# A change to a kernel

A Trainium2 kernel in raw Bass. Each change is traced through the code before it is run; then its result is given, and at the end why.

## The inputs

From the reference program:

~~~python
kernel_name = 'mk_gnn_ffn_d1_gnn_r8_933d51'
~~~

The reference program's inputs, by name, type and shape:

~~~text
x: float32 [1250, 512]
src: int32 [20000]
dst: int32 [20000]
L0_gnn_W_self: float32 [512, 512]
L0_gnn_W_neigh: float32 [512, 512]
L0_gnn_b: float32 [512]
L0_ffn_w_gate: float32 [1408, 512]
L0_ffn_w_up: float32 [1408, 512]
L0_ffn_w_down: float32 [512, 1408]
~~~

## The kernel

This version passes the check below. Parts that the changes do not touch are left out, as marked.

~~~python
from contextlib import ExitStack
import concourse.bass as bass
from concourse import mybir
F32 = mybir.dt.float32
F32R = mybir.dt.float32r
BF16 = mybir.dt.bfloat16
U16 = mybir.dt.uint16
I32 = mybir.dt.int32
ALU = mybir.AluOpType
ACT = mybir.ActivationFunctionType
P = 128
WIN = 40
# ... lines 13 to 15 left out
Q_EPS = 1e-5
SLOPE = 0.01
def gnn_ffn(nc, x, src, dst, w_self, w_neigh, bias, w_gate, w_up, w_down, out):
    N, D = x.shape
    E = src.shape[0]
    F = w_gate.shape[0]
    TP = 125
    NT = N // TP
    KD = D // P
    NF = F // P
    NC = -(-E // P)
    NCP = 160
    EPD = E // N
    STEP = P // EPD
    LEAD = (WIN - STEP) // 2
    NB = -(-N // WIN)
    assert (N, D, E, F) == (TP * NT, 512, EPD * N, 1408) and NC == 157 and WIN % STEP == 0
# ... lines 33 to 40 stand in the diff
    base = 17408
# ... lines 42 to 49 stand in the diff
    assert base <= 229368, base
    used = {"small": 0}
    def place(name, shape, dt, region, offset=0):
        return nc.alloc_sbuf_tensor_at(name, shape, dt, offset=at[region] + offset)
    def small(name, shape, dt):
        width = {F32: 4, F32R: 4, I32: 4, BF16: 2, U16: 2}[dt]
        for n in shape[1:]:
# ... lines 57 to 63 stand in the diff
    tq_d = place("tq_d", [P, KD, F], BF16, "tq_d")
# ... lines 65 to 75 stand in the diff
    assert RW == D and MAGS * RW * 4 <= HOT * NT * WIN * 2 + 96
    y_hi = place("y_hi", [TP, NT, D], F32R, "y")
    y_lo = place("y_lo", [TP, NT, D], F32R, "y", NT * D * 4)
# ... lines 79 to 85 stand in the diff
    h_lo = place("h_lo", [P, h_slots, CW], F32R, "y", h_slots * CW * 4)
    g_acc = place("g_acc", [P, 2, CW], F32, "y", 8 * CW * 4)
    u_acc = place("u_acc", [P, 2, CW], F32, "y", 10 * CW * 4)
    sg = place("sg", [P, 2, CW], F32, "y", 12 * CW * 4)
    hh = place("hh", [P, 2, CW], F32, "y", 14 * CW * 4)
    t_gu = place("t_gu", [P, 2, 2, D], F32R, "a")
    t_d = place("t_d", [P, 2, D], F32R, "a", 16 * D)
# ... lines 93 to 99 stand in the diff
    ones_r = small("ones_r", [P, 2], F32R)
    eps = small("eps", [P, 1], F32)
    iota = small("iota", [P, 512], U16)
    win0 = small("win0", [P, NCP], F32)
    dst_f = small("dst_f", [P, NCP], F32)
    src_hi = small("src_hi", [P, NCP], F32)
    src_lo = small("src_lo", [P, NCP], F32)
    key = small("key", [P, NCP], F32)
# ... lines 108 to 114 stand in the diff
    thr = small("thr", [P, 132], F32)
    bn = small("bn", [P, NT, 6], F32)
    mv = small("mv", [P, NT, 2], F32)
    sd = small("sd", [P, NT], F32)
    rs = small("rs", [P, NT], F32)
    rdeg = small("rdeg", [P, NT], F32)
# ... lines 121 to 123 left out
    mv1 = small("mv1", [P, NT, 2], F32)
    sd1 = small("sd1", [P, NT], F32)
    rs1 = small("rs1", [P, NT], F32)
# ... lines 127 to 133 stand in the diff
        bank = [ctx.enter_context(nc.psum_tensor(f"bank{i}", [P, 512], F32)) for i in range(8)]
        def bf(i):
            return bank[i][:, :].bitcast(BF16)
        def sem(name):
            return ctx.enter_context(nc.semaphore(name))
        const_done = sem("const_done")
# ... lines 140 to 142 left out
        w_neigh_in = sem("w_neigh_in")
        w_self_in = sem("w_self_in")
        bias_in = sem("bias_in")
        raw_in = [sem(f"raw_in{i}") for i in range(RAWS)]
        out_done = sem("out_done")
        prep = sem("prep")
# ... lines 149 to 156 left out
        y_ready = sem("y_ready")
        z_ready = sem("z_ready")
        yhi_done = sem("yhi_done")
        ylo_done = sem("ylo_done")
        z_out = sem("z_out")
        z_done = sem("z_done")
        src_wide = sem("src_wide")
        hot_made = sem("hot_made")
        hot_used = sem("hot_used")
        block_done = sem("block_done")
# ... lines 167 to 172 stand in the diff
        def chunks_in(slot):
            def upto(s):
# ... lines 175 to 184 left out
        loads = []
# ... lines 186 to 195 left out
        job_load = [(l, i) for l, (_, n) in enumerate(loads) for i in range(n)]
        JOBS = len(job_load)
        load_end = [sum(n for _, n in loads[:l + 1]) for l in range(len(loads))]
# ... lines 199 to 204 left out
        def raw_of(j):
            l, i = job_load[j]
            return raw[:, l % RAWS, i * P:(i + 1) * P]
# ... lines 208 to 214 stand in the diff
                return max(0, min(JOBS1, -(-JOBS1 * (s - lag + 1) // (SLOTS - 16))))
            return range(upto(slot - 1), upto(slot))
        GB, GC = 50, 32
        GK, GQ = N // GB, NCP // GC
        gen_hot = sem("gen_hot")
        gen_used = sem("gen_used")
        gen_out = sem("gen_out")
        gen_sum = sem("gen_sum")
        gen_taken = sem("gen_taken")
        deg_rows = sem("deg_rows")
        deg_row_out = sem("deg_row_out")
        deg_ready = sem("deg_ready")
        rdeg_done = sem("rdeg_done")
        n_ready = sem("n_ready")
        hsum = sem("hsum")
        leaky = sem("leaky")
        squares = sem("squares")
# ... lines 232 to 235 left out
        root1 = sem("root1")
        rstd1 = sem("rstd1")
# ... lines 238 to 249 stand in the diff
        NU = len(UNITS)
        assert NU == 3 * NF and CT[2][1] * TQ <= CW + CT[2][0] * TQ
        unit = {fc: u for u, fc in enumerate(UNITS)}
# ... lines 253 to 269 left out
        for n in range(NU + LAG):
# ... lines 271 to 275 left out
            for u in FINAL:
                if n == (u + LAG + 1 if u < NU - 3 else NU + LAG - 1):
                    for t in range(*CT[UNITS[u][1]]):
# ... lines 279 to 285 stand in the diff
                added[p] = len(added) + 1
        out_of = {t: v for v in FINAL for t in range(*CT[UNITS[v][1]])}
# ... lines 288 to 323 left out
        def nodes_of(u):
            a, b = CT[UNITS[u][1]]
            return slice(a * TQ, b * TQ)
# ... lines 327 to 417 stand in the diff
            def load_x(g):
                a, b = LN_GROUPS[g]
                rows = x[a * TP:b * TP, :].rearrange("(t p) d -> p t d", p=TP)
# ... lines 421 to 427 stand in the diff
                n = E // P - P
                sp.dma_start(e_i[0:n, 2 * i + 1, :], v[P * P:(P + n) * P].rearrange("(c e) -> c e", e=P)).then_inc(edges_in, 16)
# ... lines 430 to 436 stand in the diff
            for l, (w, n) in enumerate(loads):
                if l >= RAWS:
                    sp.wait_ge(ternary, load_end[l - RAWS])
                sp.dma_start(raw[:, l % RAWS, 0:n * P], w).then_inc(raw_in[l % RAWS], 16)
            for t, what in pieces:
                if what == "O":
                    if by_act(t, what):
                        sp.wait_ge(d_added, added[t, what])
# ... lines 445 to 450 left out
        def _(pool):
# ... lines 452 to 455 left out
            for m in (ident, ident_b):
                nc.gpsimd.affine_select(out=m[:], in_=m[:], compare_op=ALU.is_equal, fill=0.0, base=0,
                                        pattern=[[-1, P]], channel_multiplier=1).then_inc(const_done, 1)
            nc.gpsimd.iota(win0[:], pattern=[[STEP, NCP]], base=-LEAD, channel_multiplier=0,
                           allow_small_or_imprecise_dtypes=True).then_inc(const_done, 1)
            nc.gpsimd.iota(iota[:], pattern=[[1, 512]], base=0, channel_multiplier=0,
                           allow_small_or_imprecise_dtypes=True).then_inc(const_done, 1)
            nc.gpsimd.iota(blk0[:], pattern=[[GB, GK]], base=0, channel_multiplier=0,
# ... lines 464 to 489 stand in the diff
                    w = width(u)
                    pool.wait_ge(silu_done, u + 1)
# ... lines 492 to 494 left out
                    nc.gpsimd.tensor_tensor(hh[:, u % 2, 0:w], sg[:, u % 2, 0:w], u_acc[:, u % 2, 0:w], ALU.mult).then_inc(h_done, 1)
# ... lines 496 to 509 left out
        def _(act):
# ... lines 511 to 520 left out
            def batches_in(slot):
                cs = chunks_in(slot + 3)
                return [c // SB for c in cs if c % SB == 0]
            def abs_of(j):
                l, i = job_load[j]
                act.wait_ge(raw_in[l % RAWS], 16 * (l // RAWS + 1))
                if i == 0 and l >= MAGS:
                    act.wait_ge(ternary, load_end[l - MAGS])
# ... lines 529 to 535 stand in the diff
                    act.wait_ge(prep, 6)
                for b in batches_in(slot):
                    spread_src(b)
                if slot == 0:
# ... lines 540 to 542 left out
                    nc.scalar.activation(xnT[:, 0, 0:KD * TP], bank[3][:, 0:KD * TP], ACT.Copy).then_inc(xnT_done, 1)
# ... lines 544 to 546 left out
                if slot == 11:
                    layernorm_root(LN_GROUPS[3], stats, mv, sd, root)
# ... lines 549 to 557 stand in the diff
                if slot < SLOTS:
                    for j in jobs_in(slot, 6):
                        abs_of(j)
                    for k in blocks_ending(slot):
                        act.wait_ge(block_done, k + 1)
                        n = min(WIN, N - k * WIN)
                        nc.scalar.activation(
# ... lines 565 to 573 stand in the diff
            def normalize1(t):
                act.wait_ge(rstd1, 2 * t + 2)
                if t >= 2:
                    act.wait_ge(x1n_T, t - 1)
                nc.scalar.activation(xn[0:TP, t % 2, :], x_sb[:, t, :], ACT.Identity, bias=shift[0:TP, t:t + 1],
# ... lines 579 to 585 stand in the diff
            def ternary_out(f, down):
                act.wait_ge(t_ready, turn_T["T", f, down] + 1)
                if f >= 2:
                    act.wait_ge(piece_ready, index[last_of[f - 2], "D0" if down else "U3"] + 1)
                if not down:
                    nc.scalar.activation(t_gu[:, f % 2, :, :].rearrange("p a d -> p (a d)"), bf(7)[:, 0:2 * D],
                                         ACT.Sign).then_inc(t_done, 1)
                else:
                    nc.scalar.activation(t_d[:, f % 2, :], bf(7)[:, 0:D], ACT.Sign).then_inc(t_done, 1)
            for n in range(NT):
                if n == NT - 1:
                    act.wait_ge(n_ready, NT)
                    ternary_out(0, 0)
                act.wait_ge(leaky, n + 1)
                if n >= 1:
                    act.wait_ge(squares, n)
                nc.scalar.activation(bank[3][0:TP, :], z[:, n, :], ACT.Square, accum_out=ss[0:TP, n:n + 1]).then_inc(squares, 1)
                act.wait_ge(squares, n + 1)
# ... lines 604 to 609 left out
                else:
                    if n >= 3:
# ... lines 612 to 619 stand in the diff
                nc.scalar.activation(to, bank_of(u, what)[:, 0:width(u)], ACT.Copy, scale=nscale[:, j:j + 1]).then_inc(act_took, 1)
# ... lines 621 to 674 left out
        def _(dve):
            steps = [0]
            def link(ins):
                steps[0] += 1
                ins.then_inc(prep, 1)
                dve.wait_ge(prep, steps[0])
# ... lines 681 to 692 left out
            def reciprocals(i):
                a, b = LN_GROUPS[i]
                dve.wait_ge(root, i + 1)
# ... lines 696 to 705 stand in the diff
            reciprocals(0)
            normalize(0)
            dve.wait_ge(edges_in, 96)
            nc.vector.tensor_copy(e_f[:], e_i[:]).then_inc(prep, 1)
# ... lines 710 to 723 left out
            link(nc.vector.scalar_tensor_tensor(out=tmp[:], in0=key[:], scalar=1.0, in1=win0[:], op0=ALU.add, op1=ALU.mult))
            link(nc.vector.tensor_scalar(key[:], tmp[:], 1.0, None, ALU.subtract))
# ... lines 726 to 734 stand in the diff
                    statistics(LN_GROUPS[2])
# ... lines 736 to 749 left out
                if slot < SLOTS:
                    for c in chunks_in(slot + 1):
# ... lines 752 to 756 left out
                        if c >= HOT:
                            dve.wait_ge(hot_used, c - HOT + 1)
                        nc.vector.tensor_scalar(hot_dst[:, c % HOT, :], iota[:, 0:NT * WIN], key[:, c:c + 1], None,
# ... lines 760 to 777 stand in the diff
                nc.vector.scalar_tensor_tensor(out=z[:, t, :], in0=z[:, t, :], scalar=SLOPE, in1=z[:, t, :],
                                               op0=ALU.mult, op1=ALU.max).then_inc(leaky, 1)
            def residual(t, between=None):
# ... lines 781 to 783 left out
                nc.vector.reciprocal(inv[0:TP, t:t + 1], nrm[0:TP, t:t + 1]).then_inc(inv_done, 1)
# ... lines 785 to 793 left out
            def shift1(t):
                dve.wait_ge(root1, t + 1)
                nc.vector.reciprocal(rs1[0:TP, t:t + 1], sd1[0:TP, t:t + 1]).then_inc(rstd1, 1)
                dve.wait_ge(rstd1, 2 * t + 1)
                nc.vector.scalar_tensor_tensor(out=shift[0:TP, t:t + 1], in0=mv1[0:TP, t, 0:1], scalar=-1.0, in1=rs1[0:TP, t:t + 1],
                                               op0=ALU.mult, op1=ALU.mult).then_inc(rstd1, 1)
            def x1_low(t):
                dve.wait_ge(xhi_done, t + 1)
                nc.vector.tensor_tensor(x1_lo[:, t, 0:KD * TQ], x1_bank(t)[:, 0:KD * TQ],
                                        x1_hi[:, t, :, :].rearrange("p k s -> p (k s)").bitcast(F32),
                                        ALU.subtract).then_inc(xlo_done, 1)
            for n in range(NT):
                neighbour_sum(n)
                if n >= 1:
                    residual(n - 1, between=n)
                else:
                    leak(n)
                if n >= 2:
                    shift1(n - 2)
                if n >= 4:
# ... lines 814 to 819 stand in the diff
                w, k, j = width(u), int(what[1]), job_of(u, what)
                to = {"G": g_acc[:, u % 2, 0:w], "U": u_acc[:, u % 2, 0:w], "D": acc[:, k, nodes_of(u)]}[what[0]]
                dve.wait_ge(piece_ready, index[u, what] + 1)
# ... lines 823 to 840 left out
            for n in range(NU + LAG):
# ... lines 842 to 862 left out
                for t, what in pieces:
                    if what == "O" and n == turn_of[t, what] and not by_act(t, what):
                        dve.wait_ge(piece_ready, index[t, what] + 1)
                        nc.vector.tensor_tensor(x_sb[:, t, :], bank_of(t, what)[0:TP, :], x_sb[:, t, :],
                                                ALU.add).then_inc(dve_took, 1)
        @block.tensor
        def _(pe):
            def transpose_xn(t, ready, to, done, n=TP):
                pe.wait_ge(ready, t + 1)
# ... lines 872 to 877 stand in the diff
                for k, d0, w0, n in parts:
                    if c == first_chunk[k] and k >= 3:
                        pe.wait_ge(block_out, k - 2)
                    last = nc.tensor.matmul(
# ... lines 882 to 884 left out
                        start=c == first_chunk[k], stop=c == last_chunk[k], skip_group_check=True)
                    if c == last_chunk[k]:
# ... lines 887 to 893 stand in the diff
                if i == 0:
                    pe.wait_ge(xnT_done, t + 1)
# ... lines 896 to 906 stand in the diff
                    pe.wait_ge(prep, 2)
                    for e, (rows, col) in enumerate(((P, 0), (32, P), (P, NCP), (32, NCP + P))):
                        last = nc.tensor.transpose(bank[5][:, col:col + rows], e_f[0:rows, e, :], ident[0:rows, 0:rows])
                    last.then_inc(edges_T, 1)
                if slot == 5:
# ... lines 912 to 928 stand in the diff
                            last = nc.tensor.transpose(bf(7)[:, a * D + k * P:a * D + (k + 1) * P],
                                                       tq_gu[:, a * NF + f, k * P:(k + 1) * P], ident_b[:])
                else:
# ... lines 932 to 966 stand in the diff
                if through7[i - 1][0] == "T":
                    pe.wait_ge(t_done, turn_T[through7[i - 1]] + 1)
                else:
                    pe.wait_ge(xlo_done, through7[i - 1][1] + 1)
# ... lines 971 to 974 left out
            for i, (u, what) in enumerate(pieces):
                if i >= len(RING):
# ... lines 977 to 984 stand in the diff
                    for o in range(1, KD):
                        if by_act(v, f"D{o}"):
                            pe.wait_ge(d_added, added[v, f"D{o}"])
                    for k in range(KD):
                        last = nc.tensor.transpose(bank_of(u, what)[0:TP, k * P:(k + 1) * P], acc[:, k, u * TQ:u * TQ + TP], ident[:])
                    last.then_inc(piece_ready, 1)
# ... lines 991 to 1032 left out
~~~

## The check

Each version is built for the chip and then run in the instruction-level simulator with its race detector on. The run must end, and the outputs must be finite and agree with the reference within bounds. A version can fail by a data race, a semaphore race, a deadlock, NaN or inf, wrong values, a read of memory that it has not written, or a refusal by the build. The simulator fills memory that was never written with NaN and refuses most reads of bytes that still belong to an earlier tile.

## Change 1, to the kernel above

~~~diff
--- before.py
+++ after.py
@@ -33,8 +33,9 @@
     HOT = 5
     RW = 4 * P
     RAWS = 4
-    ROW = [(0, 418), (418, 416), (834, 416)]
-    ROW_BANK = [2, 3, 1]
+    DEG = [(0, 3), (3, 6), (6, NT)]
+    DEG_SLOT = [36, 57]
+    DEG_COL = 500
     TQ = 126
     CT = [(0, 3), (3, 6), (6, NT)]
     CW = 512
@@ -42,8 +43,8 @@
     at = {}
     for name, size in (
         ("x", NT * D * 4), ("tq_gu", 2 * NF * D * 2), ("tq_d", KD * F * 2), ("xz", NT * D * 4), ("raw", RAWS * RW * 4),
-        ("w", KD * 2 * D * 4), ("hot", HOT * NT * WIN * 2 + 96), ("y", 2 * NT * D * 4), ("a", NT * N * 4),
-        ("xn", 2 * D * 4), ("small", 12288),
+        ("w_n", KD * D * 4), ("hot", HOT * NT * WIN * 2 + 96), ("w_s", KD * D * 4), ("y", 2 * NT * D * 4), ("a", NT * N * 4),
+        ("xn", 2 * D * 4), ("small", 13184),
     ):
         at[name] = base
         base += -(-size // 32) * 32
@@ -57,7 +58,7 @@
             width *= n
         o = used["small"]
         used["small"] = o + -(-width // 32) * 32
-        assert used["small"] <= 12288, 0
+        assert used["small"] <= 13184, 0
         return place(name, shape, dt, "small", o)
     x_sb = place("x_sb", [TP, NT, D], F32, "x")
     tq_gu = place("tq_gu", [P, 2 * NF, D], BF16, "tq_gu")
@@ -65,11 +66,11 @@
     xnT = place("xnT", [P, NT, D], F32, "xz")
     z = place("z", [TP, NT, D], F32, "xz")
     raw = place("raw", [P, RAWS, RW], F32, "raw")
-    w_sb = place("w_sb", [P, KD, 2 * D], F32, "w")
+    w_n = place("w_n", [P, KD, D], F32, "w_n")
+    w_s = place("w_s", [P, KD, D], F32, "w_s")
     hot_dst = place("hot_dst", [P, HOT, NT * WIN], BF16, "hot")
     SB, SBS = 8, 3
     hot_src = place("hot_src", [P, SBS, SB, P], BF16, "tq_d")
-    deg_row = place("deg_row", [2, N], F32, "w")
     MAGS = 2
     mag_early = place("mag_early", [P, MAGS, RW], F32, "y", (2 * NT - MAGS) * D * 4)
     mag_late = place("mag_late", [P, MAGS, RW], F32, "hot")
@@ -79,7 +80,7 @@
     a_t = place("a_t", [TP, NT, N], F32R, "a")
     e_i = place("e_i", [P, 4, P], I32, "a")
     e_f = place("e_f", [P, 4, P], F32, "a", 4 * P * 4)
-    x1_hi = place("x1_hi", [P, NT, KD, TQ], F32R, "w")
+    x1_hi = place("x1_hi", [P, NT, KD, TQ], F32R, "w_n")
     x1_lo = place("x1_lo", [P, NT, KD * P], F32R, "xz")
     h_slots = 4
     h_hi = place("h_hi", [P, h_slots, CW], F32R, "y")
@@ -93,7 +94,8 @@
     acc = place("acc", [P, KD, NT * TQ], F32, "a", 24 * D)
     d_one = place("d_one", [P, 3, 2, CW], F32, "a", 32512)
     assert 24 * D + KD * NT * TQ * 4 <= 32512 and 32512 + 6 * CW * 4 <= NT * N * 4
-    assert 16 * CW * 4 <= at["a"] - at["y"] and NT * KD * TQ * 4 <= at["y"] - at["w"]
+    assert 16 * CW * 4 <= at["a"] - at["y"] and NT * KD * TQ * 4 <= at["y"] - at["w_n"]
+    assert 4 * KD * TQ * 4 <= at["hot"] - at["w_n"] and 6 * KD * TQ * 4 <= at["w_s"] - at["w_n"]
     ident = small("ident", [P, P], F32)
     ident_b = small("ident_b", [P, P], BF16)
     ones = small("ones", [P, P], F32)
@@ -108,7 +110,6 @@
     tmp = small("tmp", [P, NCP], F32)
     inside = small("inside", [P, 1], F32)
     flag = small("flag", [P, 1], I32)
-    good = small("good", [P, 1], F32)
     bias_b = small("bias_b", [P, D], F32)
     absum = small("absum", [P, 132], F32)
     nscale = small("nscale", [P, 132], F32)
@@ -127,7 +128,7 @@
     shift = small("shift", [P, NT], F32)
     hot_gen = place("hot_gen", [P, NT * 50], BF16, "hot")
     src_gen = place("src_gen", [P, P], BF16, "hot", 1024)
-    deg_sum = small("deg_sum", [P, NT], F32)
+    deg_row = small("deg_row", [2, DEG_COL], F32)
     blk0 = small("blk0", [P, 25], F32)
     xn = place("xn", [TQ, 2, D], F32, "xn")
     with ExitStack() as ctx:
@@ -167,6 +168,7 @@
         block_out = sem("block_out")
         abs_done = sem("abs_done")
         scales = sem("scales")
+        nscales = sem("nscales")
         ternary = sem("ternary")
         SLOTS = 8 * NT
         FIRST = 6
@@ -208,7 +210,10 @@
         def mag_of(j):
             l, i = job_load[j]
             return (mag_early if l < LOADS1 else mag_late)[:, l % MAGS, i * P:(i + 1) * P]
-        LOADS1 = 2 * NF + 3
+        Z1 = list(range(0, NT, 2))
+        Z2 = list(range(1, NT, 2))
+        z_place = {t: i for i, t in enumerate(Z1 + Z2)}
+        LOADS1 = 15
         JOBS1 = load_end[LOADS1 - 1]
         def jobs_in(slot, lag):
             def upto(s):
@@ -238,12 +243,12 @@
         normed1 = sem("normed1")
         x1n_T = sem("x1n_T")
         def x1_bank(t):
-            return bank[4 + t % 2 if t < 7 else 7]
+            return bank[t % 2 if t < 7 else 7]
         xhi_done = sem("xhi_done")
         xlo_done = sem("xlo_done")
         NL = len(loads) - LOADS1
         def down_jobs(n):
-            lo, hi = (LOADS1 + max(0, min(NL, 3 * i // 2)) for i in (n, n + 1))
+            lo, hi = (LOADS1 + max(0, min(NL, 3 * i + (i > 0))) for i in (n, n + 1))
             return range(load_end[lo - 1], load_end[hi - 1])
         UNITS = [(0, 0), (0, 1), (1, 0), (1, 1), (0, 2), (1, 2)]
         UNITS += [(f, c) for f in range(2, NF - 2) for c in range(3)] + [(f, c) for c in (2, 0, 1) for f in (NF - 2, NF - 1)]
@@ -279,7 +284,7 @@
                         pieces.append((t, "O"))
                         turn_of[t, "O"] = n
         index = {p: i for i, p in enumerate(pieces)}
-        RING = [2, 6, 0, 1, 5, 3, 4]
+        RING = [2, 6, 1, 0, 4, 3, 5]
         added = {}
         for p in pieces:
             if by_act(*p) and (p[1] == "O" or p[1][0] == "D" and UNITS[p[0]][0]):
@@ -327,91 +332,80 @@
         def job_of(u, what):
             f, k = UNITS[u][0], int(what[1])
             return {"G": KD * f + k, "U": KD * (NF + f) + k, "D": 2 * KD * NF + down_order.index((k, f))}[what[0]]
-        def general_dve(dve):
-            any_outside = dve.value_load(flag[0:1, 0:1])
+        def general_dve(dve, any_outside):
             with dve.If(any_outside):
                 dve.wait_ge(block_out, NB)
                 dve.wait_ge(hot_used, NC - 1)
                 dve.sem_inc(gen_out, 1)
-                dve.sem_inc(gen_taken, 1)
-                for sweep in range(2):
+                with dve.Fori(0, GK) as k:
                     with dve.Fori(0, GQ) as q:
-                        with dve.Fori(0, GK) as k:
-                            cs = bass.ds(q * GC, GC)
-                            dve.drain()
-                            dve.wait_ge(gen_sum, 1 + (sweep * GQ + q) * NT)
-                            nc.vector.tensor_scalar(tmp[:, 0:GC], dst_f[:, cs], blk0[:, bass.ds(k, 1)], None, ALU.subtract)
-                            dve.drain()
-                            nc.vector.tensor_scalar(win0[:, 0:GC], tmp[:, 0:GC], 0.0, None, ALU.is_ge)
-                            dve.drain()
-                            nc.vector.scalar_tensor_tensor(out=win0[:, 0:GC], in0=tmp[:, 0:GC], scalar=float(GB - 1),
-                                                           in1=win0[:, 0:GC], op0=ALU.is_le, op1=ALU.mult)
-                            nc.vector.scalar_tensor_tensor(out=key[:, 0:GC], in0=src_hi[:, cs], scalar=float(GB),
-                                                           in1=tmp[:, 0:GC], op0=ALU.mult, op1=ALU.add)
-                            dve.drain()
-                            nc.vector.scalar_tensor_tensor(out=tmp[:, 0:GC], in0=key[:, 0:GC], scalar=1.0, in1=win0[:, 0:GC],
-                                                           op0=ALU.add, op1=ALU.mult)
-                            dve.drain()
-                            nc.vector.tensor_scalar(key[:, 0:GC], tmp[:, 0:GC], 1.0, None, ALU.subtract)
-                            dve.drain()
-                            nc.vector.tensor_copy(tmp[:, 0:GC], src_lo[:, cs])
-                            dve.drain()
-                            done = ((sweep * GQ + q) * GK + k) * GC
-                            for j in range(GC):
-                                dve.wait_ge(gen_used, 1 + done + j)
-                                nc.vector.tensor_scalar(src_gen[:, 0:TP], iota[:, 0:TP], tmp[:, j:j + 1], None, ALU.is_equal)
-                                nc.vector.tensor_scalar(hot_gen[:, 0:NT * GB], iota[:, 0:NT * GB], key[:, j:j + 1], None,
-                                                        ALU.is_equal).then_inc(gen_hot, 1)
-                            dve.wait_ge(gen_used, 1 + done + GC)
-                            for s in range(NT):
-                                last = nc.vector.tensor_scalar(a_t[:, s, bass.ds(k * GB, GB)], bank[7][0:TP, s * GB:(s + 1) * GB],
-                                                               1.0, None, ALU.mult)
-                            last.then_inc(gen_out, 1)
-                        for t in range(NT):
-                            dve.wait_ge(gen_sum, 1 + (sweep * GQ + q) * NT + t + 1)
-                            if sweep == 0:
-                                nc.vector.tensor_copy(tmp[0:TP, 0:1], bank[6][0:TP, 0:1])
-                                dve.drain()
-                                nc.vector.tensor_tensor(deg_sum[0:TP, t:t + 1], deg_sum[0:TP, t:t + 1], tmp[0:TP, 0:1],
-                                                        ALU.add).then_inc(gen_taken, 1)
-                            else:
-                                nc.vector.scalar_tensor_tensor(out=z[:, t, :], in0=bank[6][0:TP, :], scalar=deg_sum[0:TP, t:t + 1],
-                                                               in1=z[:, t, :], op0=ALU.mult, op1=ALU.add).then_inc(gen_taken, 1)
-                    if sweep == 0:
+                        cs = bass.ds(q * GC, GC)
                         dve.drain()
-                        nc.vector.tensor_scalar(rdeg[0:TP, :], deg_sum[0:TP, :], 1.0, None, ALU.max)
+                        nc.vector.tensor_scalar(tmp[:, 0:GC], dst_f[:, cs], blk0[:, bass.ds(k, 1)], None, ALU.subtract)
                         dve.drain()
-                        nc.vector.reciprocal(deg_sum[0:TP, :], rdeg[0:TP, :])
+                        nc.vector.tensor_scalar(win0[:, 0:GC], tmp[:, 0:GC], 0.0, None, ALU.is_ge)
                         dve.drain()
-        def general_pe(pe):
-            any_outside = pe.value_load(flag[0:1, 0:1])
+                        nc.vector.scalar_tensor_tensor(out=win0[:, 0:GC], in0=tmp[:, 0:GC], scalar=float(GB - 1),
+                                                       in1=win0[:, 0:GC], op0=ALU.is_le, op1=ALU.mult)
+                        nc.vector.scalar_tensor_tensor(out=key[:, 0:GC], in0=src_hi[:, cs], scalar=float(GB),
+                                                       in1=tmp[:, 0:GC], op0=ALU.mult, op1=ALU.add)
+                        dve.drain()
+                        nc.vector.scalar_tensor_tensor(out=tmp[:, 0:GC], in0=key[:, 0:GC], scalar=1.0, in1=win0[:, 0:GC],
+                                                       op0=ALU.add, op1=ALU.mult)
+                        dve.drain()
+                        nc.vector.tensor_scalar(key[:, 0:GC], tmp[:, 0:GC], 1.0, None, ALU.subtract)
+                        dve.drain()
+                        nc.vector.tensor_copy(tmp[:, 0:GC], src_lo[:, cs])
+                        dve.drain()
+                        done = (k * GQ + q) * GC
+                        for j in range(GC):
+                            dve.wait_ge(gen_used, 1 + done + j)
+                            nc.vector.tensor_scalar(src_gen[:, 0:TP], iota[:, 0:TP], tmp[:, j:j + 1], None, ALU.is_equal)
+                            nc.vector.tensor_scalar(hot_gen[:, 0:NT * GB], iota[:, 0:NT * GB], key[:, j:j + 1], None,
+                                                    ALU.is_equal).then_inc(gen_hot, 1)
+                    dve.wait_ge(gen_used, 1 + (k + 1) * (GQ * GC))
+                    for s in range(NT):
+                        last = nc.vector.tensor_scalar(a_t[:, s, bass.ds(k * GB, GB)], bank[7][0:TP, s * GB:(s + 1) * GB],
+                                                       1.0, None, ALU.mult)
+                    last.then_inc(gen_out, 1)
+                for c, (a, b) in enumerate(DEG[:2]):
+                    dve.wait_ge(gen_sum, c + 1)
+                    nc.vector.tensor_copy(deg_row[:, 0:(b - a) * TP], bank[7][0:2, 0:(b - a) * TP]).then_inc(gen_taken, 1)
+                dve.wait_ge(gen_sum, 3)
+        def degree_row(c):
+            a, b = DEG[c]
+            n = (b - a) * TP + (b - a) % 2
+            for s in range(NT):
+                last = nc.tensor.matmul(bank[7][0:2, 0:n], ones_r[0:TP, :], a_t[:, s, a * TP:a * TP + n],
+                                        start=s == 0, stop=s == NT - 1)
+            return last
+        def degree_columns(c):
+            a, b = DEG[c]
+            for t in range(a, b):
+                last = nc.tensor.matmul(bank[7][0:TP, DEG_COL + t:DEG_COL + t + 1], deg_row[0:1, (t - a) * TP:(t - a + 1) * TP],
+                                        ones[0:1, 0:1], start=True, stop=True, skip_group_check=True)
+            return last
+        def general_pe(pe, any_outside):
             with pe.If(any_outside):
-                pe.wait_ge(z_done, NT)
-                pe.wait_ge(ylo_done, NT)
+                pe.wait_ge(deg_row_out, 2)
                 pe.sem_inc(gen_used, 1)
-                pe.sem_inc(gen_sum, 1)
-                for sweep in range(2):
-                    with pe.Fori(0, GQ) as q:
-                        with pe.Fori(0, GK) as k:
-                            done = ((sweep * GQ + q) * GK + k) * GC
-                            pe.wait_ge(gen_out, 1 + (sweep * GQ + q) * GK + k)
-                            for j in range(GC):
-                                pe.wait_ge(gen_hot, done + j + 1)
-                                nc.tensor.matmul(bank[7][0:TP, 0:NT * GB], src_gen[:, 0:TP], hot_gen[:, 0:NT * GB],
-                                                 start=j == 0, stop=j == GC - 1).then_inc(gen_used, 1)
-                        pe.wait_ge(gen_out, 1 + (sweep * GQ + q + 1) * GK)
-                        for t in range(NT):
-                            pe.wait_ge(gen_taken, 1 + (sweep * GQ + q) * NT + t)
-                            if sweep == 0:
-                                for s in range(NT):
-                                    last = nc.tensor.matmul(bank[6][0:TP, 0:2], a_t[:, s, t * TP:(t + 1) * TP], ones_r[0:TP, :],
-                                                            start=s == 0, stop=s == NT - 1)
-                            else:
-                                for s in range(NT):
-                                    for y in (y_hi, y_lo):
-                                        last = nc.tensor.matmul(bank[6][0:TP, :], a_t[:, s, t * TP:(t + 1) * TP], y[:, s, :],
-                                                                start=s == 0 and y is y_hi, stop=s == NT - 1 and y is y_lo)
-                            last.then_inc(gen_sum, 1)
+                with pe.Fori(0, GK) as k:
+                    pe.wait_ge(gen_out, 1 + k)
+                    for j in range(GC):
+                        pe.wait_ge(gen_hot, k * (GQ * GC) + j + 1)
+                        nc.tensor.matmul(bank[7][0:TP, 0:NT * GB], src_gen[:, 0:TP], hot_gen[:, 0:NT * GB],
+                                         start=j == 0, stop=False, skip_group_check=True).then_inc(gen_used, 1)
+                    with pe.Fori(1, GQ) as q:
+                        for j in range(GC):
+                            pe.wait_ge(gen_hot, (k * GQ + q) * GC + j + 1)
+                            nc.tensor.matmul(bank[7][0:TP, 0:NT * GB], src_gen[:, 0:TP], hot_gen[:, 0:NT * GB],
+                                             start=False, stop=False, skip_group_check=True).then_inc(gen_used, 1)
+                pe.wait_ge(gen_out, 1 + GK)
+                for c in range(2):
+                    degree_row(c).then_inc(gen_sum, 1)
+                    pe.wait_ge(gen_taken, c + 1)
+                    last = degree_columns(c)
+                last.then_inc(gen_sum, 1)
         block = ctx.enter_context(nc.Block())
         @block.sync
         def _(sp):
@@ -421,7 +415,7 @@
                 sp.dma_start(x_sb[0:112, a:b, :], rows[0:112]).then_inc(x_in[g], 16)
                 sp.dma_start(x_sb[112:TP, a:b, :], rows[112:TP]).then_inc(x_in[g], 16)
             load_x(0)
-            sp.dma_start(w_sb[:, :, 0:D], w_neigh.rearrange("(k p) n -> p k n", p=P)).then_inc(w_neigh_in, 16)
+            sp.dma_start(w_n[:], w_neigh.rearrange("(k p) n -> p k n", p=P)).then_inc(w_neigh_in, 16)
             sp.wait_ge(const_done, 1)
             for i, v in enumerate((src, dst)):
                 sp.dma_start(e_i[:, 2 * i, :], v[0:P * P].rearrange("(c e) -> c e", e=P)).then_inc(edges_in, 16)
@@ -430,7 +424,7 @@
                 sp.dma_start(e_i[n:n + 1, 2 * i + 1, 0:E - (P + n) * P],
                              v[(P + n) * P:E].rearrange("(c e) -> c e", c=1)).then_inc(edges_in, 16)
             load_x(1)
-            sp.dma_start(w_sb[:, :, D:2 * D], w_self.rearrange("(k p) n -> p k n", p=P)).then_inc(w_self_in, 16)
+            sp.dma_start(w_s[:], w_self.rearrange("(k p) n -> p k n", p=P)).then_inc(w_self_in, 16)
             load_x(2)
             load_x(3)
             sp.dma_start(bias_b[:, :], bias.rearrange("(a n) -> a n", a=1).to_broadcast([P, D])).then_inc(bias_in, 16)
@@ -464,26 +458,26 @@
                            allow_small_or_imprecise_dtypes=True).then_inc(const_done, 1)
             nc.gpsimd.memset(ones[:], 1.0).then_inc(const_done, 1)
             nc.gpsimd.memset(eps[:], LN_EPS).then_inc(const_done, 1)
-            nc.gpsimd.memset(deg_sum[:], 0.0).then_inc(const_done, 1)
             nc.gpsimd.memset(xn[:], 0.0).then_inc(const_done, 1)
             def scales_of(l):
                 js = slice(load_end[l] - loads[l][1], load_end[l])
                 pool.wait_ge(abs_done, load_end[l])
                 nc.gpsimd.tensor_scalar(thr[:, js], absum[:, js], 0.5 / P, 0.5 * Q_EPS, ALU.mult, ALU.add).then_inc(scales, 1)
-                nc.gpsimd.tensor_scalar(nscale[:, js], absum[:, js], 1.0 / P, Q_EPS, ALU.mult, ALU.add).then_inc(scales, 1)
-            for slot in range(SLOTS + 8):
-                t, i = divmod(slot, 8)
-                for j in jobs_in(slot, 7):
+            def add_bias(t):
+                pool.wait_ge(z_out, z_place[t] + 1)
+                nc.gpsimd.tensor_tensor(z[:, t, :], z[:, t, :], bias_b[0:TP, :], ALU.add).then_inc(z_done, 1)
+            for l in range(LOADS1):
+                scales_of(l)
+            pool.wait_ge(bias_in, 16)
+            add_bias(0)
+            for n in range(NT):
+                for j in down_jobs(n):
                     l, g = job_load[j]
                     if g == loads[l][1] - 1:
                         scales_of(l)
-                if i == 4 and 1 <= t <= NT:
-                    if t == 1:
-                        pool.wait_ge(bias_in, 16)
-                    pool.wait_ge(z_out, t)
-                    nc.gpsimd.tensor_tensor(z[:, t - 1, :], z[:, t - 1, :], bias_b[0:TP, :], ALU.add).then_inc(z_done, 1)
-            for l in range(LOADS1, len(loads)):
-                scales_of(l)
+                if n + 1 < NT:
+                    add_bias(n + 1)
+            nc.gpsimd.tensor_scalar(nscale[:, 0:JOBS], absum[:, 0:JOBS], 1.0 / P, Q_EPS, ALU.mult, ALU.add).then_inc(nscales, 1)
             for n in range(NU + LAG):
                 if 1 <= n < NU:
                     u = n - 1
@@ -529,7 +523,14 @@
                 if j == JOBS1:
                     act.wait_ge(rdeg_done, 1)
                 nc.scalar.activation(mag_of(j), raw_of(j), ACT.Abs, accum_out=absum[:, j:j + 1]).then_inc(abs_done, 1)
-            act.wait_ge(const_done, 12)
+            def z_from_bank(t):
+                act.wait_ge(z_ready, z_place[t] + 1)
+                nc.scalar.activation(z[:, t, :], bank[6][0:TP, :], ACT.Copy).then_inc(z_out, 1)
+            def degree_out(c):
+                n = (DEG[c][1] - DEG[c][0]) * TP
+                act.wait_ge(deg_rows, c + 1)
+                nc.scalar.activation(deg_row[:, 0:n], bank[7][0:2, 0:n], ACT.Copy).then_inc(deg_row_out, 1)
+            act.wait_ge(const_done, 11)
             for slot in range(SLOTS + 8):
                 t, i = divmod(slot, 8)
                 if slot == FIRST - 3:
@@ -549,9 +550,8 @@
                 if i == 1 and 1 <= t <= NT:
                     act.wait_ge(y_ready, t)
                     nc.scalar.activation(y_hi[:, t - 1, :], bank[4 + (t - 1) % 2][0:TP, :], ACT.Copy).then_inc(yhi_done, 1)
-                if i == 2 and 1 <= t <= NT:
-                    act.wait_ge(z_ready, t)
-                    nc.scalar.activation(z[:, t - 1, :], bank[6 + (t - 1) % 2][0:TP, :], ACT.Copy).then_inc(z_out, 1)
+                if i == 2 and t - 1 in Z1:
+                    z_from_bank(t - 1)
                 if i == 5 and t + 1 < NT:
                     act.wait_ge(xn_T, t + 2)
                     nc.scalar.activation(xnT[:, t + 1, 0:KD * TP], bank[3][:, 0:KD * TP], ACT.Copy).then_inc(xnT_done, 1)
@@ -565,9 +565,8 @@
                             a_t[:, :, k * WIN:k * WIN + n],
                             bank[k % 3][0:TP, 0:NT * WIN].rearrange("p (s d) -> p s d", d=WIN)[:, :, 0:n],
                             ACT.Copy).then_inc(block_out, 1)
-            for c, (s0, n) in enumerate(ROW):
-                act.wait_ge(deg_rows, c + 1)
-                nc.scalar.activation(deg_row[:, s0:s0 + n], bank[ROW_BANK[c]][0:2, 0:n], ACT.Copy).then_inc(deg_row_out, 1)
+                    if slot - 1 in DEG_SLOT:
+                        degree_out(DEG_SLOT.index(slot - 1))
             def root_of(t):
                 act.wait_ge(stats1, t + 1)
                 nc.scalar.activation(sd1[0:TP, t:t + 1], mv1[0:TP, t:t + 1, 1], ACT.Sqrt, bias=eps[0:TP, :]).then_inc(root1, 1)
@@ -579,7 +578,7 @@
                                      scale=rs1[0:TP, t:t + 1]).then_inc(normed1, 1)
             def x1_high(t):
                 act.wait_ge(x1n_T, t + 1)
-                if t == 8:
+                if t == 4:
                     act.wait_ge(ternary, JOBS)
                 nc.scalar.activation(x1_hi[:, t, :, :].rearrange("p k s -> p (k s)"), x1_bank(t)[:, 0:KD * TQ],
                                      ACT.Copy).then_inc(xhi_done, 1)
@@ -612,8 +611,13 @@
                         x1_high(n - 3)
                     if n >= 2:
                         normalize1(n - 2)
+                if n < len(Z2):
+                    z_from_bank(Z2[n])
+                if n == 0:
+                    degree_out(2)
                 for j in down_jobs(n):
                     abs_of(j)
+            act.wait_ge(nscales, 1)
             def take(u, what, to):
                 act.wait_ge(piece_ready, index[u, what] + 1)
                 j = job_of(u, what)
@@ -696,10 +700,10 @@
                 nc.vector.reciprocal(rs[0:TP, a:b], sd[0:TP, a:b]).then_inc(rstd, 1)
                 dve.wait_ge(rstd, i + 1)
             def ternary_of(j):
-                dve.wait_ge(scales, 2 * job_load[j][0] + 2)
+                dve.wait_ge(scales, job_load[j][0] + 1)
                 nc.vector.scalar_tensor_tensor(out=tq_of(j), in0=mag_of(j), scalar=thr[:, j:j + 1], in1=raw_of(j),
                                                op0=ALU.is_gt, op1=ALU.mult).then_inc(ternary, 1)
-            dve.wait_ge(const_done, 12)
+            dve.wait_ge(const_done, 11)
             nc.vector.tensor_copy(ones_r[:], ones[:, 0:2]).then_inc(prep, 1)
             steps[0] += 1
             statistics(LN_GROUPS[0])
@@ -726,9 +730,8 @@
             reciprocals(1)
             normalize(1)
             dve.wait_ge(edges_T, 2)
-            nc.vector.tensor_scalar(good[:], bank[5][:, 2 * NCP:2 * NCP + 1], float(E), None, ALU.is_equal).then_inc(prep, 1)
-            nc.vector.tensor_scalar(flag[:], bank[5][:, 2 * NCP:2 * NCP + 1], float(E), None, ALU.is_lt).then_inc(prep, 1)
-            steps[0] += 2
+            link(nc.vector.tensor_scalar(flag[:], bank[5][:, 2 * NCP:2 * NCP + 1], float(E), None, ALU.is_lt))
+            any_outside = dve.value_load(flag[0:1, 0:1])
             for slot in range(SLOTS + 8):
                 t, i = divmod(slot, 8)
                 if slot == 5:
@@ -760,18 +763,18 @@
                                                 ALU.is_equal).then_inc(hot_made, 1)
                 for j in jobs_in(slot, 10):
                     ternary_of(j)
-            general_dve(dve)
-            dve.wait_ge(deg_ready, 1)
-            nc.vector.tensor_scalar(rdeg[0:TP, :], bank[2][0:TP, 0:NT], 1.0, None, ALU.max).then_inc(rdeg_done, 1)
-            dve.wait_ge(rdeg_done, 1)
-            nc.vector.reciprocal(rs[0:TP, :], rdeg[0:TP, :]).then_inc(rdeg_done, 1)
-            dve.wait_ge(rdeg_done, 2)
-            nc.vector.tensor_scalar(rdeg[0:TP, :], rs[0:TP, :], good[0:TP, :], None, ALU.mult).then_inc(rdeg_done, 1)
-            dve.wait_ge(rdeg_done, 3)
+            general_dve(dve, any_outside)
+            def inverse_degrees(a, b, columns, step):
+                dve.wait_ge(deg_ready, columns)
+                nc.vector.tensor_scalar(rs[0:TP, a:b], bank[7][0:TP, DEG_COL + a:DEG_COL + b], 1.0, None, ALU.max).then_inc(rdeg_done, 1)
+                dve.wait_ge(rdeg_done, step + 1)
+                nc.vector.reciprocal(rdeg[0:TP, a:b], rs[0:TP, a:b]).then_inc(rdeg_done, 1)
+                dve.wait_ge(rdeg_done, step + 2)
+            inverse_degrees(0, DEG[1][1], 2, 0)
             def neighbour_sum(t):
                 dve.wait_ge(n_ready, t + 1)
                 dve.wait_ge(z_done, t + 1)
-                nc.vector.scalar_tensor_tensor(out=z[:, t, :], in0=bank[t % 2][0:TP, :], scalar=rdeg[0:TP, t:t + 1],
+                nc.vector.scalar_tensor_tensor(out=z[:, t, :], in0=bank[4 + t % 2][0:TP, :], scalar=rdeg[0:TP, t:t + 1],
                                                in1=z[:, t, :], op0=ALU.mult, op1=ALU.add).then_inc(hsum, 1)
             def leak(t):
                 dve.wait_ge(hsum, t + 1)
@@ -814,6 +817,9 @@
                     x1_low(n - 4)
                 for j in down_jobs(n - 1):
                     ternary_of(j)
+                if n == 2:
+                    inverse_degrees(DEG[2][0], DEG[2][1], 3, 2)
+            dve.wait_ge(nscales, 1)
             shift1(NT - 2)
             x1_low(6)
             def take(u, what):
@@ -872,6 +878,11 @@
                 for k in range(KD):
                     last = nc.tensor.transpose(to[:, k * n:(k + 1) * n], xn[0:n, t % 2, k * P:(k + 1) * P], ident[0:n, 0:n])
                 last.then_inc(done, 1)
+            def own_product(t, k):
+                last = nc.tensor.matmul(bank[6][0:TP, :], xnT[:, t, k * TP:(k + 1) * TP], w_s[:, k, :],
+                                        start=k == 0, stop=k == KD - 1)
+                if k == KD - 1:
+                    last.then_inc(z_ready, 1)
             def add_chunk(c):
                 pe.wait_ge(hot_made, c + 1)
                 parts = window(c)
@@ -887,7 +898,7 @@
                         last.then_inc(block_done, 1)
                     elif (k, d0, w0, n) == parts[-1]:
                         last.then_inc(hot_used, 1)
-            pe.wait_ge(const_done, 12)
+            pe.wait_ge(const_done, 11)
             transpose_xn(0, normed, bank[3], xn_T)
             for slot in range(SLOTS):
                 t, i = divmod(slot, 8)
@@ -896,11 +907,12 @@
                     if t == 0:
                         pe.wait_ge(w_neigh_in, 16)
                     if t == 1:
-                        pe.wait_ge(prep, 14)
+                        pe.wait_ge(prep, 13)
+                        any_outside = pe.value_load(flag[0:1, 0:1])
                     if t >= 2:
                         pe.wait_ge(ylo_done, t - 1)
-                if i == 4 and t >= 2:
-                    pe.wait_ge(z_out, t - 1)
+                if i == 4 and t in Z1 and t:
+                    pe.wait_ge(z_out, z_place[t])
                 if slot == 4:
                     pe.wait_ge(w_self_in, 16)
                 if slot == 1:
@@ -912,17 +924,27 @@
                     pe.wait_ge(prep, 9)
                     nc.tensor.matmul(bank[5][:, 2 * NCP:2 * NCP + 1], ones[:], inside[:], start=True, stop=True).then_inc(edges_T, 1)
                 k, half = i % 4, i // 4
-                to = bank[(6 if half else 4) + t % 2]
-                last = nc.tensor.matmul(to[0:TP, :], xnT[:, t, k * TP:(k + 1) * TP], w_sb[:, k, half * D:(half + 1) * D],
-                                        start=k == 0, stop=k == KD - 1)
-                if k == KD - 1:
-                    last.then_inc(z_ready if half else y_ready, 1)
+                if half == 0:
+                    last = nc.tensor.matmul(bank[4 + t % 2][0:TP, :], xnT[:, t, k * TP:(k + 1) * TP], w_n[:, k, :],
+                                            start=k == 0, stop=k == KD - 1)
+                    if k == KD - 1:
+                        last.then_inc(y_ready, 1)
+                elif t in Z1:
+                    own_product(t, k)
                 if i == 4 and t + 1 < NT:
                     transpose_xn(t + 1, normed, bank[3], xn_T)
                 for c in chunks_in(slot):
                     add_chunk(c)
+                if slot in DEG_SLOT:
+                    c = DEG_SLOT.index(slot)
+                    pe.wait_ge(block_out, -(-DEG[c][1] * TP // WIN))
+                    degree_row(c).then_inc(deg_rows, 1)
+                if slot - 3 in DEG_SLOT:
+                    c = DEG_SLOT.index(slot - 3)
+                    pe.wait_ge(deg_row_out, c + 1)
+                    degree_columns(c).then_inc(deg_ready, 1)
             def ternary_in(f, down):
-                pe.wait_ge(ternary, JOBS if down else JOBS1)
+                pe.wait_ge(ternary, JOBS if down else 2 * NF * KD)
                 if not down:
                     for a in range(2):
                         for k in range(KD):
@@ -932,35 +954,36 @@
                     for o in range(KD):
                         last = nc.tensor.transpose(bf(7)[:, o * P:(o + 1) * P], tq_d[:, o, f * P:(f + 1) * P], ident_b[:])
                 last.then_inc(t_ready, 1)
-            general_pe(pe)
-            pe.wait_ge(prep, 1)
-            for c, (s0, n) in enumerate(ROW):
-                pe.wait_ge(block_out, NB if c == len(ROW) - 1 else max(-(-(s0 + n) // WIN), NB - 2))
-                for s in range(NT):
-                    last = nc.tensor.matmul(bank[ROW_BANK[c]][0:2, 0:n], ones_r[0:TP, :], a_t[:, s, s0:s0 + n],
-                                            start=s == 0, stop=s == NT - 1)
-                last.then_inc(deg_rows, 1)
-            pe.wait_ge(ylo_done, NT)
+            general_pe(pe, any_outside)
             for n in range(NT):
+                pe.wait_ge(block_out, min(NB, -(-(n + 1) * TP // WIN)))
                 if n >= 2:
                     pe.wait_ge(hsum, n - 1)
-                if n == 1:
-                    pe.wait_ge(deg_row_out, len(ROW))
-                    for t in range(NT):
-                        last = nc.tensor.matmul(bank[2][0:TP, t:t + 1], deg_row[0:1, t * TP:(t + 1) * TP], ones[0:1, 0:1],
-                                                start=True, stop=True, skip_group_check=True)
-                    last.then_inc(deg_ready, 1)
                 for s in range(NT):
+                    if n == 0:
+                        pe.wait_ge(ylo_done, s + 1)
                     for y in (y_hi, y_lo):
-                        last = nc.tensor.matmul(bank[n % 2][0:TP, :], a_t[:, s, n * TP:(n + 1) * TP], y[:, s, :],
+                        last = nc.tensor.matmul(bank[4 + n % 2][0:TP, :], a_t[:, s, n * TP:(n + 1) * TP], y[:, s, :],
                                                 start=s == 0 and y is y_hi, stop=s == NT - 1 and y is y_lo)
                 last.then_inc(n_ready, 1)
+                if n < len(Z2):
+                    t = Z2[n]
+                    pe.wait_ge(z_out, z_place[t])
+                    for k in range(KD):
+                        own_product(t, k)
+                if n == 0:
+                    pe.wait_ge(block_out, NB)
+                    degree_row(2).then_inc(deg_rows, 1)
+                if n == 1:
+                    pe.wait_ge(deg_row_out, 3)
+                    degree_columns(2).then_inc(deg_ready, 1)
                 if 3 <= n:
                     t = n - 3
                     if t >= 2:
                         pe.wait_ge(xlo_done, t - 1)
                     transpose_xn(t, normed1, x1_bank(t), x1n_T, TQ)
                 if n == NT - 2:
+                    pe.wait_ge(rdeg_done, 4)
                     ternary_in(0, 0)
             def through_bank7(e):
                 i = through7.index(e)
@@ -977,8 +1000,8 @@
                     old = pieces[i - len(RING)]
                     pe.wait_ge(took_sem(*old), took[old])
                 else:
-                    pe.wait_ge(*{2: (rdeg_done, 1), 6: (z_out, NT), 0: (hsum, NT - 1), 1: (hsum, NT), 5: (xlo_done, 6),
-                                 3: (squares, NT), 4: (xlo_done, 7)}[RING[i]])
+                    pe.wait_ge(*{2: (block_out, NB), 6: (z_out, NT), 0: (xlo_done, 7), 1: (xlo_done, 6), 4: (hsum, NT - 1),
+                                 3: (squares, NT), 5: (hsum, NT)}[RING[i]])
                 if what == "O":
                     v = out_of[u]
                     pe.wait_ge(dve_took, took[v, "D0"])
~~~

### Trace

1. Hunks in order.
- ROW/ROW_BANK become DEG, DEG_SLOT, DEG_COL=500 (bank 7).
- Region "w" splits into w_n and w_s around "hot"; small grows to 13184.
- deg_row moves to small; good and deg_sum go.
- x1_hi starts at w_n.
- New semaphore nscales.
- Z1/Z2/z_place are added; LOADS1 goes 25 → 15.
- x1_bank uses banks 0/1; down_jobs gets 3*i+(i>0); RING is permuted.
- The general path becomes one sweep on bank 7.
- SP loads w_n and w_s.
- Pool: one scales increment per load, biases after the early loads, one nscale instruction at the end.
- ACT: z_from_bank, degree_out, x1_high wait at t==4, nscales wait.
- DVE: new scales count, flag read early, inverse_degrees, neighbour sums from banks 4/5.
- PE: own_product on bank 6, degree rows in slots 36 and 57, Z2 products in the final loop, new first-use waits.

2. Space. N=1250, NT=10, D=512, F=1408, NF=11. From 17408: x 20480 → 37888; tq_gu 22528 → 60416; tq_d 11264 → 71680; xz 20480 → 92160; raw 8192 → 100352; w_n 8192 → 108544; hot 4096 → 112640; w_s 8192 → 120832; y 40960 → 161792; a 50016 → 211808; xn 4096 → 215904; small 13184 → 229088. This is at most 229368, so the base assert holds. The printed small tensors come to 12928 bytes with deg_row at 2016, leaving 256 for lines 121 to 123. Three [P, NT] tensors (ss, nrm and inv have that shape) would take 192. Those lines are left out, and nothing printed breaks the limit.

3. x1_hi overlap. One t takes 4*126*4 = 2016 bytes. t=0..3 end at 8064, inside w_n's 8192; t=4,5 end at 12096, inside hot (to 12288); t=6 onward enters w_s. Total 20160 is at most 20480. w_n is last read in slot 75. w_s is last read by own_product(9) in PE trip 4, and ACT's z_from_bank(9) waits for it before x1_high(6) in trip 9. mag_late in hot is guarded by `if t == 4: act.wait_ge(ternary, JOBS)`. Closed.

4. z and xnT share "xz". Is xnT[1] overwritten before its late product? z[1] is written by z_from_bank(1), which waits for `z_ready, z_place[1] + 1` = 6. That increment is on own_product(1)'s last matmul. Bank 6 reuse waits for z_out 5, which the five Z1 copies supply. The ring's bank 6 waits for z_out 10. Closed.

5. Degrees. Row 0 reads a_t columns 0..375 and waits for block_out ceil(375/40)=10, that is 400 columns. Row 1 reads 375..750 and waits for 19, that is 760 columns. Row 2 reads 750..1249 behind NB=32. The rows fill bank 7 columns 0..499 at most, and the degree columns sit at 500..509. Row 1's start matmul clears written bits over the bank, not data, as the Trainium skill's PSUM page states, so earlier degree columns survive. The row matmuls overwrite columns 0..499 only after deg_row_out. Closed. chunks_in is partly left out; about two chunks a slot put chunk 51 near slot 30 and chunk 96 near slot 51, before 36 and 57.

6. Flag. `link(...)` replaces two increments with one, and PE's wait goes 14 → 13. The count agrees with the removal of `good`. DVE waits inside link before value_load. Closed.

7. Early loads. JOBS1 = load_end[14]. The first 22 loads being gate/up with 4 jobs each fits `2 * NF * KD` = 88 and the 132-wide absum, so JOBS1 = 60. jobs_in caps at JOBS1, so DVE's slot loop raises ternary to exactly load_end[14]. Pool's scales_of(0..14) needs only abs_done, and ternary_of waits for scales l+1. No cycle there.

8. Late loads. down_jobs(n) has bounds 15 + max(0, min(NL, 3i+(i>0))) for i=n, n+1. For n=0: i=0 gives 0 and i=1 gives 4, so loads 15, 16, 17 and 18. For n=1: 4..7, loads 19 to 21. Before the change 3i//2 gave at most two loads a trip, equal to MAGS=2. Does ACT trip 0 complete four loads with two magnitude buffers?

9. ACT trip 0. It waits for leaky 1, then runs z_from_bank(1) and degree_out(2), all served by PE trip 0. Then it runs abs_of over loads 15 to 18. `if i == 0 and l >= MAGS: act.wait_ge(ternary, load_end[l - MAGS])`: load 15 waits for load_end[13] and load 16 for load_end[14], both met. Load 17 waits for load_end[15] (64), above the 60 that the slot loop gives. So ACT stops until DVE runs load 15's ternaries.

10. DVE. The final loop's ternaries are `for j in down_jobs(n - 1): ternary_of(j)`. In trip 0 down_jobs(-1) has both bounds at load_end[14] and is empty. In trip 1 it covers loads 15 to 18, but the trip begins with neighbour_sum(1): `dve.wait_ge(z_done, t + 1)`, that is z_done ≥ 2. The ternaries come later in the same in-order stream.

11. Who gives z_done 2? Only Pool's add_bias. add_bias(0) before the loop gives 1. Pool trip n=0 runs `for j in down_jobs(n)` with scales_of first, and only then `add_bias(n + 1)`. scales_of(17) has `pool.wait_ge(abs_done, load_end[l])` and needs load 17's abs. ACT has not issued it.

12. The cycle: ACT's abs of load 17 waits for ternary of load 15; DVE's ternary of load 15 stands behind z_done 2; Pool's second bias stands behind scales_of(17); scales_of(17) waits for ACT's abs of load 17. Could another increment break it? Printed ternary increments come only from ternary_of, z_done only from add_bias, abs_done only from abs_of. SP does not matter: load 17's raw slot needs ternary load_end[13], which is met. Whether NL truncates the range: JOBS covers 132 columns with at most 4 jobs a load, so there are at least 33 loads and NL is at least 18. The four-load range stands.

13. Are the data or the general path able to avoid it? general_dve and general_pe touch none of abs_done, scales, ternary or z_done. The cycle is independent of the inputs and of timing.

14. Remaining places. nscale reads absum after every scales_of has waited. The ring's first-use waits name the last reader of banks 0, 1, 4 and 5: hsum for 4 and 5, xlo_done for 0 and 1. PE waits for rdeg_done 4 before ternary_in(0,0) reuses bank 7. Nothing there is met before the stall.

15. Weighing. Storage, PSUM reuse and counts close where printed. The circular wait of steps 9 to 12 is certain on every schedule and comes at the start of the final neighbour loop, before any output. The forecast is a deadlock among ACT, DVE and Pool.

Verdict before the run: it deadlocks (chance of passing: 4 in 100).

### Result

The version failed with a data race.

~~~text
PsumBankConflict: PSUM bank conflict (core 0): PE WRITE(bank7) and the earlier DVE READ(bank7) both use PSUM bank 7, partitions 0-31, and nothing orders them: the earlier instruction is DVE instruction #295 and engine PE is only synchronized with DVE instructions through #294.
Prior Instruction I-2883 : DVE TensorScalarPtr wait:S[deg_ready]>=2 out=[dt.float32@rs_99_set:[[10, 125], [1, 6]]] in=[dt.float32@bank7_set+500:[[512, 125], [1, 6]], 1] op0=AluOpType.max reverse0=False op1=AluOpType.bypass reverse1=False apply_transpose=False is_tensor_scalar_addr=False is_scalar_tensor_tensor=False is_tensor_tensor_scan=False negate_second_output=False  update:S[rdeg_done]++1
Current Instruction I-5034 :  PE Matmult wait:S[block_out]>=32 out=[dt.float32@bank7_set:[[512, 2], [1, 500]]] in=[dt.float32r@a_t_63_set+750:[[12500, 125], [1, 500]], dt.float32r@ones_r_81_set:[[2, 125], [1, 2]]] start_tensor_calc=True stop_tensor_calc=False tile_size=(128, 32) tile_position=(0, 0) 
~~~

## Trying a fix

PE's write of bank 7 waits for `block_out` 32 and covers `a_t` columns 750 to 1249: it is `degree_row(2)` in trip 0. The earlier read is DVE instruction #295, the `ALU.max` in `inverse_degrees(0, DEG[1][1], 2, 0)`, over columns 500 to 505. It waits for `deg_ready` 2, but PE never waits for its `rdeg_done` increment. Disjoint columns do not help in one bank. Moving the degrees into bank 7 set it off; step 5 weighed only the copies to `deg_row`. PE has to wait for `rdeg_done` 1 before that row; `ternary_in(0, 0)` already waits for 4. Behind this stands the circular wait of steps 9 to 12: Pool's `add_bias(n + 1)` has to precede that trip's scales.

~~~diff
--- before.py
+++ after.py
@@ -472,10 +472,10 @@
             add_bias(0)
             for n in range(NT):
+                if n + 1 < NT:
+                    add_bias(n + 1)
                 for j in down_jobs(n):
                     l, g = job_load[j]
                     if g == loads[l][1] - 1:
                         scales_of(l)
-                if n + 1 < NT:
-                    add_bias(n + 1)
             nc.gpsimd.tensor_scalar(nscale[:, 0:JOBS], absum[:, 0:JOBS], 1.0 / P, Q_EPS, ALU.mult, ALU.add).then_inc(nscales, 1)
             for n in range(NU + LAG):
@@ -974,4 +974,5 @@
                 if n == 0:
                     pe.wait_ge(block_out, NB)
+                    pe.wait_ge(rdeg_done, 1)
                     degree_row(2).then_inc(deg_rows, 1)
                 if n == 1:
~~~

DVE reaches `rdeg_done` 1 without anything from PE's trip 0 beyond the slot loop, so the new wait is met. The bias for trip n+1 needs only `z_out` counts that ACT gives before its magnitudes of trip n, so `z_done` 2 no longer stands behind load 17. The remaining risk is in left-out lines: `root_of` likely runs in ACT's trip before the magnitudes; if later, `shift1` would close another cycle. Chance of passing: 77 in 100.

The patched version passed the check.

The pass confirms that no conflict or stall remains in the run (the patched version was not run on a chip). The patch cures the fault. The two hunks were not tested apart. "PE never waits" is too wide: PE waits for `rdeg_done` 4 in trip 8. Step 5 weighed the written bits too, not "only the copies". The place of `root_of` was a guess, since its call stands in left-out lines.

## Why change 1 failed

The rule, from the PSUM page of the Trainium skill, is that two engines are kept apart by bank and 32-partition quadrant, not by column. Before the change the degree columns stood in bank 2, and that bank's next use, in the ring, waited for `rdeg_done` 1.

The fault can show on a chip: the page says that such accesses, if they overlap in time, raise `PSUM_COLLISION`, and that colliding reads mostly return wrong data.

The trace in hindsight. Step 5 went wrong. It closed bank 7 with "The row matmuls overwrite columns 0..499 only after deg_row_out", checking data survival and the ACT reader, and left out DVE as a reader of the degree columns. It cited the PSUM page on written bits without its warning on bank collisions. Listing the accesses of bank 7 between `degree_columns(1)` and `degree_row(2)` would have shown a DVE read whose own increment is unawaited there. Step 14 saw the later `rdeg_done` wait but did not ask about the earlier write.

The cycle of steps 8 to 12 holds on recount in the printed code, though no run shows it by itself. PE reaches the conflicting write without the stalled work, so the conflict is met first, and step 15 forecast the wrong failure. Its statement that PSUM reuse closes where printed was also false, since it carried over the error of step 5. The patched version breaks that cycle by running `add_bias(n + 1)` before the scales of trip n.

To carry over. When a change packs several small results into one PSUM bank, list every engine's read and write of that bank by quadrant, whatever the columns, and find what orders each pair on different engines in one quadrant, whether one wait or a chain of waits.
